# A change to a kernel

A Trainium2 kernel in raw Bass. Each change is traced through the code before it is run; then its result is given, and at the end why.

## The inputs

The reference program's inputs, by name, type and shape:

~~~text
L0_attn_x: float32 [8, 1024, 256]
L0_attn_ln_w: float32 [256]
L0_attn_ln_b: float32 [256]
L0_attn_in_proj_w: float32 [256, 1312]
L0_attn_conv_w: float32 [768, 4]
L0_attn_conv_b: float32 [768]
L0_attn_dt_bias: float32 [32]
L0_attn_A_log: float32 [32]
L0_attn_D_skip: float32 [32]
L0_attn_rms_w: float32 [512]
L0_attn_out_proj_w: float32 [512, 256]
L0_attn_mlp_w1: float32 [256, 1024]
L0_attn_mlp_b1: float32 [1024]
L0_attn_mlp_w2: float32 [1024, 256]
L0_attn_mlp_b2: float32 [256]
L0_ffn_w1_w: float32 [1024, 256]
L0_ffn_w1_s: float32 [1024]
L0_ffn_w2_w: float32 [1024, 256]
L0_ffn_w2_s: float32 [1024]
L0_ffn_h1_w: float32 [1024, 1024]
L0_ffn_h1_s: float32 [1024]
L0_ffn_h2_w: float32 [1024, 1024]
L0_ffn_h2_s: float32 [1024]
L0_ffn_w3_w: float32 [256, 1024]
L0_ffn_w3_s: float32 [256]
L0_c: float32 [8, 256]
L0_wmod: float32 [256, 1536]
~~~

## The kernel

This version passes the check below. Parts that the changes do not touch are left out, as marked.

~~~python
from contextlib import ExitStack
import concourse.bass as bass
from concourse import mybir
ALU = mybir.AluOpType
ACT = mybir.ActivationFunctionType
AX = mybir.AxisListType
F32 = mybir.dt.float32
F32R = mybir.dt.float32r
BF16 = mybir.dt.bfloat16
I32 = mybir.dt.int32
P = 128
B, L, D = 8, 1024, 256
HALF = 512
NU = L // HALF
NC = HALF // P
KD = D // P
NH, HD, DS = 32, 16, 128
DI = NH * HD
QI = DI // P
# ... lines 20 to 27 left out
NG = NH // G4
EPS = 1e-5
SERIES = 7
# ... lines 31 to 35 left out
class Handover:
    def __init__(self, sem, name, keys, slots, fills=1, uses=1, both=True):
        self.full_sems = [sem(f"{name}_full{i}") for i in range(slots)]
        self.free_sems = [sem(f"{name}_free{i}") for i in range(slots)] if both else None
        self.place = {k: (i % slots, i // slots) for i, k in enumerate(keys)}
        self.rounds = [len(range(i, len(keys), slots)) for i in range(slots)]
        self.fills, self.uses = fills, uses
        self.sems = self.full_sems + (self.free_sems or [])
    def slot(self, key):
        return self.place[key][0]
    def full(self, key):
        return self.full_sems[self.slot(key)]
    def free(self, key):
        return self.free_sems[self.slot(key)]
    def turn(self, b, key):
        s, n = self.place[key]
        return b * self.rounds[s] + n
    def filled(self, b, key):
        return (self.turn(b, key) + 1) * self.fills + START
    def filled_before(self, b, key):
        return self.turn(b, key) * self.fills + START
    def used(self, b, key):
        return (self.turn(b, key) + 1) * self.uses + START
    def used_before(self, b, key):
        return self.turn(b, key) * self.uses + START
class Count:
    def __init__(self, sem, name, per):
        self.sem, self.per = sem(name), per
        self.sems = [self.sem]
    def at(self, b, n):
        return b * self.per + n + START
class Steps(Count):
# ... lines 68 to 70 left out
    def mark(self, ins):
        ins.then_inc(self.sem, 1)
        self.n += 1
        return self.n
# ... lines 75 to 81 left out
        yield from ((u, "h1", m) for m in range(KF))
        yield from ((u, "h2", m) for m in range(KF))
        yield from ((u, "o", j) for j in range(NC // 2))
BLOCKS = B * NU
# ... lines 86 to 93 stand in the diff
LAST = (CHUNKS + 1) * NG + 1
NT_AT = (0, 1)
AFFINE_AT = (1, 2)
AL_AT = (0, 1)
DT_AT = 3
# ... lines 99 to 105 stand in the diff
WEXP_AT = 15
WV_AT = 12
DTW_AT = 19
DTW_READ_AT = 20
# ... lines 110 to 122 left out
def act_bank_order():
    for S in range(FIRST, LAST):
# ... lines 125 to 130 left out
        if j < BLOCKS:
            if n in NT_AT:
                yield ("nT", j, NT_AT.index(n))
            if n == DT_AT:
                yield ("dt", j)
            if n in CONV_AT:
                yield ("in", j, QI + CONV_AT.index(n))
# ... lines 138 to 160 left out
def build(nc, x, ln_w, ln_b, w_in, conv_w, conv_b, dt_bias, a_log, d_skip, rms_w, w_out, m1, b1, m2,
          b2, w1, s1, w2, s2, h1, sh1, h2, sh2, w3, s3, cT, wmod, out):
    top = ExitStack()
    with top:
# ... lines 165 to 176 left out
        s_fill, s_const = sem("pool_constants"), sem("dve_constants")
# ... lines 178 to 206 left out
def mixer(nc, ctx, sem, g):
    ident, ones, neg_half = g["ident"], g["ones"], g["neg_half"]
    mod_d, o1_d = g["mod_d"], g["o1_d"]
    s_fill, s_const = g["s_fill"], g["s_const"]
    lnw, lnb, b1c, b2r = (g[n] for n in ("lnw", "lnb", "b1c", "b2r"))
    def sb(name, shape, dt=F32):
        return ctx.enter_context(nc.sbuf_tensor(name, shape, dt))
    win = [sb(f"win{j}", [P, KD, ZX], F32R) for j in range(2)]
    wout = sb("wout", [P, QI, D])
    wdt = sb("wdt", [P, KD, NH])
    cw = sb("cw", [P, XM, TAPS])
    cb = sb("cb", [P, XM])
    rmsw = sb("rmsw", [P, QI])
    dtb = sb("dtb", [P, 1])
# ... lines 221 to 229 stand in the diff
    blocks, chunks = range(BLOCKS), range(CHUNKS)
    groups = [(q, i) for q in chunks for i in range(NG)]
    banks = Handover(sem, "bank", list(dve_bank_order()), 3)
    ebanks = Handover(sem, "ebank", list(act_bank_order()), 3)
# ... lines 234 to 241 stand in the diff
    c_ysq = Count(sem, "y_squared", 0)
    c_dx = Count(sem, "skip_made", 0)
    c_mean = Count(sem, "square_mean_made", 0)
    c_rms = Count(sem, "rms_made", 0)
# ... lines 246 to 250 left out
    c_norm = Count(sem, "norm_made", 0)
# ... lines 252 to 254 left out
    c_cum = Count(sem, "cum_parts_made", 0)
# ... lines 256 to 264 left out
    counts = [v for v in locals().values() if isinstance(v, (Handover, Count))]
    with ExitStack() as own:
        def tmp(name, shape, dt=F32):
            return own.enter_context(nc.sbuf_tensor(name, shape, dt))
        wm1 = [tmp(f"swm1{j}", [P, KD, FF], F32R) for j in range(2)]
        wm2 = [tmp(f"swm2{j}", [P, KF, D], F32R) for j in range(2)]
        stage = tmp("stage", [P, KD * ZX])
        ct = tmp("ct", [P, KD, B])
# ... lines 273 to 278 stand in the diff
        s_stage = sem("s_stage")
        s_split = sem("s_split")
        s_ct = sem("s_ct")
        s_silu = sem("s_silu")
# ... lines 283 to 286 left out
        splits = [(g["w_in"][:, 0:ZX].rearrange("(k p) n -> p k n", p=P), win, KD, ZX),
                  (g["w_out"].rearrange("(k p) n -> p k n", p=P), None, QI, D),
# ... lines 289 to 308 left out
        def _(act):
            vecs = [(lnw[:], rows(g["ln_w"], P)), (lnb[:], rows(g["ln_b"], P)),
# ... lines 311 to 313 left out
                    (wdt[:], g["w_in"][:, ZX:ZX + NH].rearrange("(k p) n -> p k n", p=P))]
            for c in range(NC):
                vecs.append((dtb[NH * c:NH * c + NH, :], rows(g["dt_bias"], NH)))
                vecs.append((nega[NH * c:NH * c + NH, :], rows(g["a_log"], NH)))
            for h in range(HQ):
                vecs.append((dsk[HD * h:HD * h + HD, :],
                             g["d_skip"].rearrange("(q h) -> h q", h=HQ)[h].partition_broadcast(HD)))
            with nc.allow_non_contiguous_dma(reason="a few small vectors"):
                for dst, src in vecs:
                    act.dma_start(dst, src).then_inc(s_vec, 16)
            act.wait_ge(s_ct, 32)
# ... lines 325 to 330 stand in the diff
            for j in range(3):
                for k in range(KD):
                    mm = pe.matmul(mp[:, j, :], ct[:, k, :], wm[:, k, j * 512:(j + 1) * 512],
                                   start=(k == 0), stop=(k == KD - 1))
            mm.then_inc(s_mod, 1)
        @block.vector
        def _(dve):
# ... lines 338 to 349 left out
            for i, j in enumerate((2, 5)):
                gp = mod_p[:, j * D:(j + 1) * D]
                dve.tensor_scalar(ga_a[:, 0, :], gp, 0.0, 2.0, ALU.is_ge, ALU.mult).then_inc(s_small, 1)
                dve.tensor_scalar(ga_a[:, 1, :], gp, -1.0, None, ALU.mult).then_inc(s_small, 1)
                dve.wait_ge(s_small, 5 * i + 2)
                dve.tensor_scalar(ga_a[:, 0, :], ga_a[:, 0, :], 1.0, None, ALU.subtract).then_inc(s_small, 1)
# ... lines 356 to 364 left out
            for i, (_, halves, k, n) in enumerate(splits):
                dve.wait_ge(s_stage, 16 * (i + 1))
                w = stage[:, 0:k * n].rearrange("p (k n) -> p k n", k=k)
                if i == 1:
                    dve.wait_ge(s_vec, 16)
                    for q in range(k):
                        last = dve.tensor_scalar(wout[:, q, :], w[:, q, :], rmsw[:, q:q + 1], None, ALU.mult)
                    last.then_inc(s_split, 2)
                    continue
                dve.tensor_copy(halves[0][:], w).then_inc(s_split, 1)
                dve.wait_ge(s_split, 2 * i + 1)
                dve.tensor_tensor(halves[1][:], w, halves[0][:].bitcast(F32), ALU.subtract).then_inc(s_split, 1)
        @block.gpsimd
# ... lines 378 to 418 stand in the diff
    rstd = sb("rstd", [P, NC])
    mneg = sb("mneg", [P, NC])
    nmean = sb("nmean", [P, NC])
# ... lines 422 to 428 left out
    ds_ = sb("ds_", [P, P])
    dsq = sb("dsq", [P, P])
    dser = sb("dser", [P, P])
# ... lines 432 to 439 stand in the diff
    dend = sb("dend", [P, P])
    dtw = [sb(f"dtw{r}", [P, 2, NC, NH]) for r in range(2)]
    dec = [sb(f"dec{r}", [P, NC, NH]) for r in range(2)]
# ... lines 443 to 446 left out
    ecs = [sb(f"ecs{j}", [P, QI, P]) for j in range(2)]
    yoff_s = sb("yoff_s", [P, QI, P])
    dx = sb("dx", [P, QI, P])
    yin_s = sb("yin_s", [P, QI, P])
    yg = sb("yg", [P, QI, P])
    ysq = sb("ysq", [P, QI, P])
# ... lines 453 to 455 left out
    sz = [sb(f"sz{r}", [P, QI, HALF]) for r in range(2)]
    xc = [sb(f"xc{r}", [P, XM, HALF]) for r in range(2)]
    with ExitStack() as own:
        bank = [own.enter_context(nc.psum_tensor(f"bank{j}", [P, 512], F32)) for j in range(3)]
        ebank = [own.enter_context(nc.psum_tensor(f"ebank{j}", [P, 512], F32)) for j in range(3)]
        yin = [own.enter_context(nc.psum_tensor(f"yin{j}", [P, QI, P], F32)) for j in range(2)]
# ... lines 462 to 466 left out
        def full(key):
            return ring(key).full(key)
# ... lines 469 to 472 left out
        def released(eng, key):
            eng.wait_ge(free(key), ring(key).used(0, key))
        def added(eng, q):
            eng.wait_ge(c_yread.sem, c_yread.at(0, q + 1))
            if has_off(q):
                released(eng, ("yoff", q))
# ... lines 479 to 483 left out
        def _(sp):
            def load(j):
                if j % NU == 0:
                    sp.dma_start(shsc[:], mod_d[j // NU, 0:2 * D].rearrange("(j d) -> j d", d=D)
                                 .partition_broadcast(P)).then_inc(h_shsc.full(j // NU), 16)
                sp.dma_start(xs[:], g["x"][j // NU, rows_of(j), :].rearrange("(c p) d -> p c d", p=P))\
                    .then_inc(h_x.full(j), 16)
# ... lines 491 to 517 stand in the diff
                    sp.dma_start(o1_d[(i - 1) // NU, rows_of(i - 1), :].rearrange("(c p) d -> p c d", p=P), o1[:])\
                        .then_inc(c_stored.sem, 16)
                if i + 1 < BLOCKS:
                    decay_left(i + 1)
# ... lines 522 to 530 stand in the diff
                        k = dst.shape[1] // g[name].shape[1]
                        sp.dma_start(dst.rearrange("(s p) (k n) -> s p k n", s=B, k=k)[b],
                                     g[name].rearrange("(k s p) n -> s p k n", k=k, s=B)[b]).then_inc(s_copy, 16)
            i = BLOCKS - 1
            released(sp, ("op", CHUNKS - 1))
            sp.dma_start(o1_d[i // NU, rows_of(i), :].rearrange("(c p) d -> p c d", p=P), o1[:])\
                .then_inc(c_stored.sem, 16)
            sp.wait_ge(c_stored.sem, c_stored.at(0, 16 * BLOCKS))
            sp.wait_ge(s_copy, 80 * B)
        @block.tensor
        def _(pe):
            def product(o, left, right, first=True, last=True):
                for n, (a, c) in enumerate(((0, 0), (0, 1), (1, 0))):
                    mm = pe.matmul(o, left[a], right[c], start=(first and n == 0), stop=(last and n == 2))
                return mm
# ... lines 546 to 548 left out
            def decay(q, i):
                key = ("eb", q, i)
                if i == 0:
                    pe.wait_ge(h_right.full(q), h_right.filled(0, q))
                    if q % NC == 0:
                        pe.wait_ge(h_left.full(q // NC), h_left.filled(0, q // NC))
                pe.matmul(fresh(key)[:], cleft[q // NC % 2][:, q % NC, :],
                          cright[q % 2][:, i // 2 * HQ + i % 2:(i // 2 + 1) * HQ:2, :], start=True, stop=True)\
                    .then_inc(full(key), 1)
            def intra(q, i):
                key = (q, i)
                if i == 0:
                    released(pe, ("bt", q))
# ... lines 562 to 564 left out
                for j in range(G4):
                    row = HD * 2 * j
                    mm = pe.matmul(yin[q % 2][row:row + 2 * HD, i // 2, :],
                                   xpad[q % 2][:, G4 * (i // 2) + j, i % 2, :, :].rearrange("s w d -> s (w d)"),
                                   mh[h_mh.slot(key)][:, j, :], start=(i % 2 == 0), stop=(i % 2 == 1),
                                   tile_position=(0, row))
                mm.then_inc(h_mh.free(key), 1)
            def state_decay(q):
# ... lines 573 to 579 stand in the diff
                key = ("op", q)
                pe.wait_ge(c_yg.sem, c_yg.at(0, q + 1))
                o = fresh(key)
                for f in range(QI):
                    pe.matmul(o[:, 0:D], yg[:, f, :], wout[:, f, :], start=(f == 0), stop=(f == QI - 1))
                pe.wait_ge(c_ysq.sem, c_ysq.at(0, q + 1))
                for f in range(QI):
                    mm = pe.matmul(o[:, D:D + 1], ysq[:, f, :], ones[:, 0:1], start=(f == 0), stop=(f == QI - 1))
                mm.then_inc(full(key), 1)
            def from_state(q):
                key = ("yoff", q)
                released(pe, ("st", q - 1))
                o = fresh(key)
                for f in range(QI):
                    mm = pe.matmul(o[:, f * P:(f + 1) * P], state[:, f * P:(f + 1) * P],
                                   xc[q // NC % 2][:, QI + 1, tokens(q)], start=True, stop=True)
                mm.then_inc(full(key), 1)
            def to_state(q):
                key = ("st", q)
                released(pe, ("bT", q))
                pe.matmul(fresh(key)[:], bt[q % 2][:], xw[q % 2][:], start=True, stop=True)\
                    .then_inc(full(key), 1)
            def x_by_token(q):
# ... lines 603 to 607 left out
                for f in range(QI):
                    mm = pe.transpose(o[:, f * P:(f + 1) * P], x_[:, f, tokens(q)], ident[:])
                mm.then_inc(full(key), 1)
            def b_by_token(q):
# ... lines 612 to 614 left out
                pe.matmul(o[:, 0:P], x_[:, QI, tokens(q)], x_[:, QI + 1, tokens(q)], start=True, stop=True)\
                    .then_inc(full(key), 1)
                key = ("bT", q)
                pe.transpose(fresh(key)[:, 0:P], x_[:, QI, tokens(q)], ident[:]).then_inc(full(key), 1)
            def transposes(j, k):
                key = ("nT", j, k)
                if k == 0:
                    pe.wait_ge(c_norm.sem, c_norm.at(0, j + 1))
                o = fresh(key)
                for c in range(NC):
                    mm = pe.transpose(o[:, c * P:(c + 1) * P], nrm[:, c, k * P:(k + 1) * P], ident[:])
                mm.then_inc(full(key), 1)
            def steps(j):
# ... lines 628 to 630 left out
                for c in range(NC):
                    for k in range(KD):
                        mm = pe.matmul(o[NH * c:NH * c + NH, 0:P], wdt[:, k, :], af[:, k, c * P:(c + 1) * P],
                                       start=(k == 0), stop=(k == KD - 1), tile_position=(0, NH * c))
                mm.then_inc(full(key), 1)
            def in_proj(j, m):
                key = ("in", j, m)
                o = fresh(key)
                for k in range(KD):
                    if m == QI:
                        pe.wait_ge(c_al.sem, c_al.at(0, KD * j + k + 1))
                    mm = product(o[:], [w[:, k, m * P:(m + 1) * P] for w in win], [a[:, k, :] for a in (ah, al)],
                                 k == 0, k == KD - 1)
                mm.then_inc(full(key), 1)
# ... lines 645 to 681 left out
        def _(act):
# ... lines 683 to 688 left out
            def normalise(j, turn):
# ... lines 690 to 696 left out
                ins.then_inc((c_first, c_norm)[turn].sem, 1)
# ... lines 698 to 712 left out
            def conv_in(j, m):
# ... lines 714 to 721 left out
                nc.scalar.activation(cin[:, m, TAPS - 1:], tile(key)[:], ACT.Copy).then_inc(free(key), 1)
            def keep_z(j, m):
# ... lines 724 to 727 left out
                nc.scalar.activation(sz[j % 2][:, m, :], tile(key)[:], ACT.Copy).then_inc(free(key), 1)
# ... lines 729 to 733 left out
            def weights(j):
                act.wait_ge(c_cum.sem, c_cum.at(0, j + 1))
# ... lines 736 to 738 left out
            def weights_by_token(j):
                key = ("dtw", j)
                made(act, key)
                if j >= 2:
                    last = NC * (j - 1) - 1
# ... lines 744 to 748 left out
            def b_by_token(q):
# ... lines 750 to 753 left out
                nc.scalar.activation(bt[q % 2][:], tile(key)[:, 0:P], ACT.Copy).then_inc(free(key), 1)
# ... lines 755 to 806 left out
        def _(pool):
# ... lines 808 to 815 left out
            def gated(q):
# ... lines 817 to 821 left out
                else:
                    pool.sem_inc(s_fill, 1)
# ... lines 824 to 840 left out
        def _(dve):
            taken = [0]
            def mark(ins):
                ins.then_inc(own_dve.sem, 1)
                taken[0] += 1
            def settled():
                dve.wait_ge(own_dve.sem, own_dve.at(0, taken[0]))
            def statistics(src):
                for c in range(NC):
                    last = dve.bn_stats(stats[:, c, :], src[:, c, :])
# ... lines 851 to 853 left out
                for c in range(NC):
                    last = dve.bn_aggr(mv[:, c, :], stats[:, c, :])
# ... lines 856 to 859 left out
            def layer_norms(j, part):
# ... lines 861 to 869 left out
                elif part == 2:
                    settled()
                    mark(dve.tensor_tensor(r[:], r[:], shsc[:, 0:1, :].to_broadcast([P, NC, D]), ALU.add))
# ... lines 873 to 875 left out
            def low(j, k):
                released(dve, ("nT", j, k))
                dve.tensor_tensor(al[:, k, :], af[:, k, :], ah[:, k, :].bitcast(F32), ALU.subtract)\
                    .then_inc(c_al.sem, 1)
            def chain(j, step):
                p_ = parts[j % 2]
                if step == 0:
                    dve.wait_ge(c_dexp.sem, c_dexp.at(0, j + 1))
                    mark(dve.tensor_scalar(dden[:], dexp[:], 2.0, None, ALU.add))
                    return
                settled()
                if step == 1:
                    mark(dve.reciprocal(dden[:], dden[:]))
                elif step == 2:
                    mark(dve.tensor_tensor(ds_[:], dexp[:], dden[:], ALU.mult))
                elif step == 3:
                    mark(dve.tensor_tensor(dsq[:], ds_[:], ds_[:], ALU.mult))
                elif step == 4:
                    mark(dve.tensor_scalar(dser[:], dsq[:], 1.0 / (2 * SERIES + 1), None, ALU.mult))
                elif step < SERIES + 4:
                    k = SERIES + 4 - step
                    mark(dve.scalar_tensor_tensor(out=dser[:], in0=dser[:], scalar=1.0 / (2 * k + 1), in1=dsq[:],
                                                  op0=ALU.add, op1=ALU.mult))
                elif step == SERIES + 4:
                    mark(dve.scalar_tensor_tensor(out=dser[:], in0=dser[:], scalar=1.0, in1=ds_[:],
                                                  op0=ALU.add, op1=ALU.mult))
                elif step == SERIES + 5:
                    mark(dve.scalar_tensor_tensor(out=dtv[:], in0=dser[:], scalar=2.0, in1=drelu[:],
                                                  op0=ALU.mult, op1=ALU.add))
                elif step == SERIES + 6:
                    mark(dve.tensor_scalar(da[:], dtv[:], nega[:], None, ALU.mult))
                elif step == SERIES + 7:
# ... lines 908 to 921 stand in the diff
                dve.tensor_tensor(wv[:], wexp[:], dtv[:], ALU.mult).then_inc(c_wv.sem, 1)
            def tap(j, m, t):
                key = ("in", j, QI + m)
                if t == 0:
                    released(dve, key)
                else:
                    dve.wait_ge(own_dve.sem, own_dve.at(0, tapped[0]))
                ins = dve.scalar_tensor_tensor(out=xc[j % 2][:, m, :], in0=cin[:, m, t:t + HALF],
                                               scalar=cw[:, m, t:t + 1], in1=xc[j % 2][:, m, :],
                                               op0=ALU.mult, op1=ALU.add)
                if t < TAPS - 2:
                    mark(ins)
# ... lines 934 to 944 left out
            def x_by_token(q):
                c, s, w_ = q % NC, q % 2, dtw[q // NC % 2]
                if c == 0:
                    released(dve, ("dtw", q // NC))
                key = ("xT", q)
                made(dve, key)
                xt = tile(key)[:].rearrange("s (h d) -> s h d", d=HD)
                dve.tensor_tensor(xpad[s][:].rearrange("s h w v d -> s h (w v) d")[:, :, 0::3, :],
                                  xt.rearrange("s (h w) d -> s h w d", w=2),
                                  w_[:, 0, c, :].rearrange("s (h w) -> s h w", w=2).unsqueeze(3)
                                  .to_broadcast([P, NH // 2, 2, HD]), ALU.mult)
                dve.tensor_tensor(xw[s][:].rearrange("s (h d) -> s h d", d=HD), xt,
# ... lines 957 to 971 left out
            def addends(q):
                last = (q, NG - 1)
                dve.wait_ge(h_mh.free(last), h_mh.used(0, last))
# ... lines 975 to 998 left out
            def new_state(q):
# ... lines 1000 to 1003 left out
                else:
                    s3 = state[:].rearrange("n (h d) -> n h d", d=HD)
                    released(dve, ("dtw", q // NC))
                    released(dve, ("st", q - 1))
                    mark(dve.tensor_tensor(s3, s3, dec[q // NC % 2][:, q % NC, :].unsqueeze(2)
                                           .to_broadcast([P, NH, HD]), ALU.mult))
# ... lines 1010 to 1013 left out
            for S in range(FIRST, LAST):
# ... lines 1015 to 1026 left out
                if i == 6 and has_chunk(q - 1):
                    square_mean(q - 1)
                if i == 7 and has_chunk(q - 1):
                    residual(q - 1)
# ... lines 1031 to 1039 stand in the diff
                        tap(j, *divmod(n - TAPS_FROM, TAPS - 1))
                    if n == TAIL_AT:
                        keep_tail(j)
                if j + 1 < BLOCKS and n in LN_AT:
                    layer_norms(j + 1, LN_AT.index(n))
MLP_BLOCKS = B * NU
# ... lines 1046 to 1054 left out
def mlp(nc, ctx, sem, g):
# ... lines 1056 to 1059 left out
    def sb(name, shape, dt=F32):
        return ctx.enter_context(nc.sbuf_tensor(name, shape, dt))
# ... lines 1062 to 1070 left out
    nrm = sb("mnrm", [P, NC, D])
# ... lines 1072 to 1081 left out
    blocks = range(MLP_BLOCKS)
    tiles = Handover(sem, "mtile", [(n, m) for n in blocks for m in range(KF)], 3)
    fronts = Handover(sem, "mfront", [(n, k) for n in blocks for k in range(KD)], 1)
    sums = [Handover(sem, f"msum{c}", list(blocks), 1) for c in range(NC)]
    h_o = Handover(sem, "mo1", list(blocks), 2, fills=16, both=False)
    h_x = Handover(sem, "mx", list(blocks), 2, fills=16, uses=16)
    h_gate = Handover(sem, "mgate", list(range(B)), 2, fills=16, both=False)
# ... lines 1089 to 1091 left out
    c_norm = Count(sem, "mnorm_made", 0)
# ... lines 1093 to 1110 left out
    with ExitStack() as own:
        tile = [own.enter_context(nc.psum_tensor(f"mtile{j}", [P, HALF], F32)) for j in range(3)]
        front = own.enter_context(nc.psum_tensor("mfront", [P, HALF], F32))
        acc = [own.enter_context(nc.psum_tensor(f"macc{c}", [P, 512], F32)) for c in range(NC)]
        block = own.enter_context(nc.Block())
        @block.sync
        def _(sp):
            start(sp, counts)
            def load(n):
                b, s = n // NU, n % 2
                if n >= 2:
                    sp.wait_ge(h_x.free(n), h_x.used_before(0, n))
                sp.dma_start(ob[s][:], o1_d[b, rows_of(n), :].rearrange("(c p) d -> p c d", p=P))\
                    .then_inc(h_o.full(n), 16)
                sp.dma_start(xb[s][:], g["x"][b, rows_of(n), :].rearrange("(c p) d -> p c d", p=P))\
                    .then_inc(h_x.full(n), 16)
                if n % NU == 0:
                    sp.dma_start(gate[b % 2][:], mod_d[b, 2 * D:3 * D].partition_broadcast(P))\
                        .then_inc(h_gate.full(b), 16)
# ... lines 1130 to 1151 left out
        def _(pe):
            def transposes(n, k):
                pe.wait_ge(c_norm.sem, c_norm.at(0, n + 1))
                pe.wait_ge(fronts.free((n, k)), fronts.used_before(0, (n, k)))
                for c in range(NC):
                    mm = pe.transpose(front[:, c * P:(c + 1) * P], nrm[:, c, k * P:(k + 1) * P], ident[:])
                mm.then_inc(fronts.full((n, k)), 1)
            def product(o, left, right, first, last):
                for t, (i, j) in enumerate(((0, 0), (0, 1), (1, 0))):
                    mm = pe.matmul(o, left[i], right[j], start=(first and t == 0), stop=(last and t == 2))
# ... lines 1162 to 1164 left out
            for n in blocks:
                for m in range(KF):
                    key = (n, m)
                    pe.wait_ge(tiles.free(key), tiles.used_before(0, key))
                    for k in range(KD):
# ... lines 1170 to 1173 left out
                        mm = product(tile[tiles.slot(key)][:], [w[:, k, m * P:(m + 1) * P] for w in wm1],
                                     [a[:, k, :] for a in (ah, al)], k == 0, k == KD - 1)
                    mm.then_inc(tiles.full(key), 1)
                for ks in (range(EARLY), range(EARLY, KF)):
                    for c in range(NC):
# ... lines 1179 to 1182 left out
                        for k in ks:
                            if c == 0:
                                pe.wait_ge(c_hl.sem, c_hl.at(0, KF * n + k + 1))
                            mm = product(acc[c][:, 0:D], [h[:, k, c * P:(c + 1) * P] for h in (hh, hl)],
                                         [w[:, k, :] for w in wm2], k == 0, k == KF - 1)
                        if ks[-1] == KF - 1:
                            mm.then_inc(sums[c].full(n), 1)
# ... lines 1190 to 1196 left out
        def _(act):
# ... lines 1198 to 1205 left out
            for n in blocks:
                for m in range(KF):
# ... lines 1208 to 1215 left out
                    for p in pieces_of(n, m):
# ... lines 1217 to 1220 left out
                        nc.scalar.activation(rounded[:], weight(i, o), ACT.Copy).then_inc(s_round, 1)
# ... lines 1222 to 1233 left out
        def _(dve):
            def variances(n):
                dve.wait_ge(h_o.full(n), h_o.filled(0, n))
                for c in range(NC):
                    last = dve.bn_stats(stats[:, c, :], ob[n % 2][:, c, :])
                last.then_inc(c_bn.sem, 1)
                dve.wait_ge(c_bn.sem, c_bn.at(0, 2 * n + 1))
                dve.sem_inc(s_const, 1)
                for c in range(NC):
                    last = dve.bn_aggr(mv[:, c, :], stats[:, c, :])
                last.then_inc(c_bn.sem, 1)
                dve.wait_ge(c_bn.sem, c_bn.at(0, 2 * n + 2))
                dve.tensor_scalar(var[:], mv[:, :, 1], EPS, None, ALU.add).then_inc(c_stat.sem, 1)
            def normalise(n):
                dve.wait_ge(c_rstd.sem, c_rstd.at(0, n + 1))
                for c in range(NC):
                    last = dve.tensor_scalar(nrm[:, c, :], ob[n % 2][:, c, :], mv[:, c, 0:1], rstd[:, c:c + 1],
                                             ALU.subtract, ALU.mult)
                last.then_inc(c_norm.sem, 1)
# ... lines 1253 to 1260 left out
            for n in blocks:
                s, b = n % 2, n // NU
                for m in range(KF):
# ... lines 1264 to 1268 left out
                    for p in pieces_of(n, m):
# ... lines 1270 to 1272 left out
                        dve.scalar_tensor_tensor(out=differs[:], in0=weight(*PIECES[p]), scalar=0.0,
                                                 in1=rounded[:].bitcast(F32), op0=ALU.add,
                                                 op1=ALU.not_equal, accum_out=count[:, p:p + 1]).then_inc(s_count, 1)
# ... lines 1276 to 1280 left out
                    if m == 1:
                        dve.wait_ge(c_norm.sem, c_norm.at(0, n + 1))
# ... lines 1283 to 1305 left out
def feed_forward(nc, ctx, sem, g):
    ident, ones, neg_half = g["ident"], g["ones"], g["neg_half"]
    mod_d, x1_d = g["mod_d"], g["x1_d"]
    s_fill, s_const = g["s_fill"], g["s_const"]
    def sb(name, shape, dt=F32):
        return ctx.enter_context(nc.sbuf_tensor(name, shape, dt))
# ... lines 1312 to 1323 left out
    banks = Handover(sem, "fbank", list(ffn_bank_order()), FFN_BANKS)
    fronts = Handover(sem, "front", [(u, k) for u in us for k in range(KD)], KD)
    xin = Handover(sem, "fx", list(us), 2, fills=16, uses=16)
# ... lines 1327 to 1330 left out
    c_norm = Count(sem, "fnorm_made", NU)
# ... lines 1332 to 1340 left out
    nrm = sb("fnrm", [P, NC, D])
# ... lines 1342 to 1348 left out
    with ExitStack() as own:
        bank = [own.enter_context(nc.psum_tensor(f"fbank{j}", [P, 512], F32)) for j in range(FFN_BANKS)]
        front = [own.enter_context(nc.psum_tensor(f"front{j}", [P, 512], F32)) for j in range(KD)]
        block = own.enter_context(nc.Block())
        @block.sync
        def _(sp):
            def load(b, u, row):
                sp.wait_ge(xin.free(u), xin.used_before(b, u))
                sp.sem_inc(s_passed, 1)
                sp.dma_start(fx[u][:], x1_d[row, u * HALF:(u + 1) * HALF, :].rearrange(
                    "(c p) d -> p c d", p=P)).then_inc(xin.full(u), 16)
                if u == 0:
                    with nc.allow_non_contiguous_dma(reason="two small vectors"):
                        sp.dma_start(csh[:], rows(mod_d[row, 3 * D:4 * D], P)).then_inc(c_mod.sem, 16)
                        sp.dma_start(csc[:], rows(mod_d[row, 4 * D:5 * D], P)).then_inc(c_mod.sem, 16)
# ... lines 1364 to 1384 left out
        def _(pe):
            def rows_of_batch(dt):
                def layer(b, u, name, w, halves, wait):
                    for m in range(KF):
                        key = (u, name, m)
                        pe.wait_ge(banks.free(key), banks.used_before(b, key))
                        for k in range(w.shape[1]):
                            if m == 0 and wait is not None:
                                pe.wait_ge(c_lo.sem, c_lo.at(b, wait + k + 1))
                            for n, h in enumerate(halves):
                                mm = pe.matmul(bank[banks.slot(key)][:], w[:, k, m * P:(m + 1) * P].bitcast(dt),
                                               h[:, k, :].bitcast(dt), start=(k + n == 0),
                                               stop=(k == w.shape[1] - 1 and n == 1))
                        mm.then_inc(banks.full(key), 1)
                def transposes(b, u):
                    pe.wait_ge(c_norm.sem, c_norm.at(b, u + 1))
                    for k in range(KD):
                        pe.wait_ge(fronts.free((u, k)), fronts.used_before(b, (u, k)))
                        for c in range(NC):
                            mm = pe.transpose(front[k][:, c * P:(c + 1) * P], nrm[:, c, k * P:(k + 1) * P], ident[:])
                        mm.then_inc(fronts.full((u, k)), 1)
                transposes(0, 0)
                with pe.Fori(0, B) as b:
                    for u in us:
                        pe.wait_ge(c_al.sem, c_al.at(b, u + 1))
                        for m in range(KF):
                            for name, w in (("a", ws[0]), ("g", ws[1])):
                                key = (u, name, m)
                                pe.wait_ge(banks.free(key), banks.used_before(b, key))
                                for k in range(KD):
                                    for n, h in enumerate((ah, al)):
                                        mm = pe.matmul(bank[banks.slot(key)][:],
                                                       w[:, k, m * P:(m + 1) * P].bitcast(dt), h[:, k, :].bitcast(dt),
                                                       start=(k + n == 0), stop=(k == KD - 1 and n == 1))
                                mm.then_inc(banks.full(key), 1)
# ... lines 1420 to 1423 left out
                        for j in range(NC // 2):
                            key = (u, "o", j)
                            pe.wait_ge(banks.free(key), banks.used_before(b, key))
                            for c in range(2 * j, 2 * j + 2):
                                for k in range(KF):
                                    if c == 0:
                                        pe.wait_ge(c_lo.sem, c_lo.at(b, at + 2 * KF + k + 1))
                                    for n, h in enumerate(hid[0]):
                                        mm = pe.matmul(bank[banks.slot(key)][:, (c % 2) * D:(c % 2 + 1) * D],
# ... lines 1433 to 1435 left out
                            mm.then_inc(banks.full(key), 1)
# ... lines 1437 to 1471 left out
        def _(pool):
# ... lines 1473 to 1475 left out
            def high(b, u):
                for k in range(KD):
                    pool.wait_ge(fronts.free((u, k)), fronts.used(b, (u, k)))
                pool.sem_inc(s_fill, 1)
# ... lines 1480 to 1482 left out
            with pool.Fori(0, B) as b:
                for u in us:
                    for i, name in enumerate(layers):
                        if i == 2:
                            high(*after_block(b, u))
                        for m in range(KF):
# ... lines 1489 to 1492 left out
                            pool.sem_inc(s_fill, 1)
# ... lines 1494 to 1496 left out
        def _(dve):
            def variances(b, u):
                dve.wait_ge(xin.full(u), xin.filled(b, u))
                for c in range(NC):
                    last = dve.bn_stats(stats[:, c, :], fx[u][:, c, :])
                last.then_inc(c_bn.sem, 1)
                dve.wait_ge(c_bn.sem, c_bn.at(b, 2 * u + 1))
                dve.sem_inc(s_const, 1)
                for c in range(NC):
                    last = dve.bn_aggr(mv[:, c, :], stats[:, c, :])
                last.then_inc(c_bn.sem, 1)
                dve.wait_ge(c_bn.sem, c_bn.at(b, 2 * u + 2))
                dve.tensor_scalar(var[:], mv[:, :, 1], EPS, None, ALU.add).then_inc(c_stat.sem, 1)
            def normalise(b, u):
                dve.wait_ge(c_rstd.sem, c_rstd.at(b, u + 1))
                for c in range(NC):
                    last = dve.tensor_scalar(nrm[:, c, :], fx[u][:, c, :], mv[:, c, 0:1], rstd[:, c:c + 1],
                                             ALU.subtract, ALU.mult)
                last.then_inc(c_norm.sem, 1)
            def front_low(b, u):
# ... lines 1517 to 1519 left out
                dve.tensor_tensor(al[:], af[:], ah[:].bitcast(F32), ALU.subtract).then_inc(c_al.sem, 1)
# ... lines 1521 to 1523 left out
            with dve.Fori(0, B) as b:
                for u in us:
# ... lines 1526 to 1528 left out
                    def low(i, m):
                        j = KF * i + m
                        dve.wait_ge(c_hi.sem, c_hi.at(b, 3 * KF * u + j + 1))
                        dve.tensor_tensor(hid[i % 2][1][:, m, :], hf[j % 3][:], hid[i % 2][0][:, m, :].bitcast(F32),
                                          ALU.subtract).then_inc(c_lo.sem, 1)
# ... lines 1534 to 1584 left out
~~~

## The check

Each version is built for the chip and then run in the instruction-level simulator with its race detector on. The run must end, and the outputs must be finite and agree with the reference within bounds. A version can fail by a data race, a semaphore race, a deadlock, NaN or inf, wrong values, a read of memory that it has not written, or a refusal by the build. The simulator fills memory that was never written with NaN and refuses most reads of bytes that still belong to an earlier tile.

## Change 1, to the kernel above

~~~diff
--- before.py
+++ after.py
@@ -86,8 +86,9 @@
 CHUNKS = BLOCKS * NC
 SPAN = NC * NG
 STRIP = 32
-LEFT = 99 + P // STRIP - 1
-NEVER = -30000.0
+LEFT = 2 * NH + 2 + P // STRIP - 1
+NEVER = -32768.0
+FILLED = 4
 LAG = 5
 MH = 7
 FIRST = -SPAN
@@ -99,7 +100,7 @@
 SOFTPLUS_AT = 4
 CHAIN_FROM = 1
 CHAIN_PER = 2
-CHAIN = SERIES + 13
+CHAIN = SERIES + 10
 CONV_AT = (5, 7, 9, 11, 13, 15)
 EVAC_AT = (6, 8, 10, 12, 14, 16)
 TAPS_FROM = 4
@@ -221,9 +222,9 @@
     nega = sb("nega", [P, 1])
     dsk = sb("dsk", [P, QI])
     tri = sb("tri", [P, P])
-    pick = sb("pick", [96, QI, P], BF16)
-    cleft = [sb(f"cleft{j}", [LEFT, NC, P], BF16) for j in range(2)]
-    cright = [sb(f"cright{j}", [LEFT, NH, P], BF16) for j in range(2)]
+    pick = sb("pick", [2 * NH, QI, P], F32R)
+    cleft = [sb(f"cleft{j}", [LEFT, NC, P], F32R) for j in range(2)]
+    cright = [sb(f"cright{j}", [LEFT, NH, P], F32R) for j in range(2)]
     state = sb("state", [P, DI])
     cin = sb("cin", [P, XM, TAPS - 1 + HALF])
     xpad = [sb(f"xpad{j}", [P, NH // 2, 2, 2, HD]) for j in range(2)]
@@ -234,8 +235,8 @@
     h_x = Handover(sem, "x", list(blocks), 1, fills=16, both=False)
     h_shsc = Handover(sem, "shsc", list(range(B)), 1, fills=16, both=False)
     h_mh = Handover(sem, "mh", groups, MH)
-    h_left = Handover(sem, "cleft", list(blocks), 2, fills=16 * 3 * NC, both=False)
-    h_right = Handover(sem, "cright", list(chunks), 2, fills=48, both=False)
+    h_left = Handover(sem, "cleft", list(blocks), 2, fills=16 * 2 * NC, both=False)
+    h_right = Handover(sem, "cright", list(chunks), 2, fills=32, both=False)
     c_yread = Count(sem, "yin_read", 0)
     c_yused = Count(sem, "addends_used", 0)
     c_yg = Count(sem, "y_gated", 0)
@@ -273,6 +274,9 @@
         wm = tmp("wm", [P, KD, 6 * D])
         mod = tmp("mod", [B, 6 * D])
         ga_a = tmp("ga_a", [B, 2, D])
+        pick_f = tmp("pick_f", [2 * NH, QI, P])
+        left_f = tmp("left_f", [LEFT, P])
+        right_f = tmp("right_f", [LEFT, NH, P])
         mp = own.enter_context(nc.psum_tensor("mp", [B, 3, 512], F32))
         s_vec = sem("s_vec")
         s_small = sem("s_small")
@@ -325,6 +329,11 @@
             nc.scalar.activation(ct[:], ct[:], ACT.Silu).then_inc(s_silu, 1)
             act.wait_ge(s_vec, 16 * len(vecs))
             nc.scalar.activation(nega[:], nega[:], ACT.Exp).then_inc(s_a, 1)
+            act.wait_ge(s_fill, FILLED)
+            nc.scalar.activation(pick[:], pick_f[:], ACT.Copy)
+            for j in range(2):
+                nc.scalar.activation(cleft[j][:], left_f[:].unsqueeze(1).to_broadcast([LEFT, NC, P]), ACT.Copy)
+                nc.scalar.activation(cright[j][:], right_f[:], ACT.Copy)
         @block.tensor
         def _(pe):
             pe.wait_ge(s_silu, 1)
@@ -378,41 +387,33 @@
         def _(pool):
             pool.memset(ident[:], 0.0)
             pool.memset(tri[:], 1.0)
-            pool.memset(pick[:], 0.0)
-            for j in range(2):
-                pool.memset(cleft[j][:], 1.0)
-                last = pool.memset(cright[j][:], 0.0)
-            last.then_inc(s_fill, 1)
+            pool.memset(pick_f[:], 0.0)
+            pool.memset(left_f[:], 1.0)
+            pool.memset(right_f[:], 0.0).then_inc(s_fill, 1)
             pool.wait_ge(s_fill, 1)
             pool.affine_select(out=ident[:], in_=ident[:], compare_op=ALU.not_equal, fill=1.0, base=0,
                                pattern=[[-1, P]], channel_multiplier=1)
             pool.affine_select(out=tri[:], in_=tri[:], compare_op=ALU.is_ge, fill=0.0, base=0,
-                               pattern=[[1, P]], channel_multiplier=-1).then_inc(s_fill, 1)
-            pool.wait_ge(s_fill, 2)
-            for j in range(3):
-                v = pick[:].rearrange("k q (h d) -> k (q h) d", d=HD)
+                               pattern=[[1, P]], channel_multiplier=-1)
+            v = left_f[2 * NH:LEFT, :]
+            pool.affine_select(out=v, in_=v, compare_op=ALU.is_ge, fill=0.0, base=STRIP,
+                               pattern=[[1, P]], channel_multiplier=-STRIP)
+            v = right_f[2 * NH:LEFT, :, :]
+            pool.affine_select(out=v, in_=v, compare_op=ALU.is_ge, fill=NEVER, base=STRIP,
+                               pattern=[[0, NH], [1, P]], channel_multiplier=-STRIP).then_inc(s_fill, 1)
+            for j in range(2):
+                pool.wait_ge(s_fill, 2 + j)
+                v = pick_f[:].rearrange("k q (h d) -> k (q h) d", d=HD)
                 pool.affine_select(out=v, in_=v, compare_op=ALU.not_equal, fill=1.0, base=-NH * j,
                                    pattern=[[-1, NH], [0, HD]], channel_multiplier=1)
-                for r in range(2):
-                    v = cright[r][0:96, :, :]
-                    last = pool.affine_select(out=v, in_=v, compare_op=ALU.not_equal, fill=-1.0,
-                                              base=-NH * j, pattern=[[-1, NH], [0, P]], channel_multiplier=1)
-                last.then_inc(s_fill, 1)
-                pool.wait_ge(s_fill, 3 + j)
-            for j in range(2):
-                v = cleft[j][96:LEFT, :, :]
-                pool.affine_select(out=v, in_=v, compare_op=ALU.is_ge, fill=0.0, base=(LEFT - 96 - 4) * STRIP,
-                                   pattern=[[0, NC], [1, P]], channel_multiplier=-STRIP)
-                v = cright[j][96:LEFT, :, :]
-                last = pool.affine_select(out=v, in_=v, compare_op=ALU.is_ge, fill=NEVER,
-                                          base=(LEFT - 96 - 4) * STRIP, pattern=[[0, NH], [1, P]],
-                                          channel_multiplier=-STRIP)
-            last.then_inc(s_fill, 1)
-            pool.wait_ge(s_fill, 6)
+                v = right_f[0:2 * NH, :, :]
+                pool.affine_select(out=v, in_=v, compare_op=ALU.not_equal, fill=-1.0, base=-NH * j,
+                                   pattern=[[-1, NH], [0, P]], channel_multiplier=1).then_inc(s_fill, 1)
+            pool.wait_ge(s_fill, FILLED)
     xs = sb("xs", [P, NC, D])
     shsc = sb("shsc", [P, 2, D])
     res = [sb(f"res{r}", [P, NC, D]) for r in range(3)]
-    nrm = sb("nrm", [P, NC, D])
+    nrm = xs
     stats = sb("stats", [P, NC, 6])
     mv = sb("mv", [P, NC, 2])
     var = sb("var", [P, NC])
@@ -432,8 +433,7 @@
     dtv = sb("dtv", [P, P])
     da = dden
     cum = sb("cum", [P, P])
-    crest = sb("crest", [P, 2, P])
-    parts = [sb(f"parts{r}", [P, 3, P], BF16) for r in range(2)]
+    parts = [sb(f"parts{r}", [P, 2, P], F32R) for r in range(2)]
     wexp = sb("wexp", [P, P])
     wv = sb("wv", [P, P])
     cend = sb("cend", [P, 1])
@@ -491,27 +491,28 @@
             def decay_right(q):
                 if q >= 2:
                     made(sp, ("eb", q - 2, NG - 1))
-                for j in range(3):
-                    sp.dma_start(cright[q % 2][96 + j:97 + j, :, :],
-                                 parts[q // NC % 2][NH * (q % NC):NH * (q % NC) + NH, j, :])\
+                for j in range(2):
+                    sp.dma_start(cright[q % 2][2 * NH + j:2 * NH + j + 1, :, :].bitcast(F32),
+                                 parts[q // NC % 2][NH * (q % NC):NH * (q % NC) + NH, j, :].bitcast(F32))\
                         .then_inc(h_right.full(q), 16)
             def decay_left(j):
                 sp.wait_ge(c_cum.sem, c_cum.at(0, j + 1))
                 if j >= 2:
                     made(sp, ("ec", NC * j - NC - 1))
                 for c in range(NC):
-                    for r in range(3):
-                        sp.dma_start(cleft[j % 2][NH * r:NH * (r + 1), c, :],
-                                     parts[j % 2][NH * c:NH * (c + 1), r, :]).then_inc(h_left.full(j), 16)
+                    for r in range(2):
+                        sp.dma_start(cleft[j % 2][NH * r:NH * (r + 1), c, :].bitcast(F32),
+                                     parts[j % 2][NH * c:NH * (c + 1), r, :].bitcast(F32)).then_inc(h_left.full(j), 16)
             load(0)
-            for j in range(2):
-                sp.wait_ge(c_norm.sem, c_norm.at(0, j + 1))
-                load(j + 1)
-                if j == 0:
-                    decay_left(0)
-                    decay_right(0)
+            released(sp, ("nT", 0, KD - 1))
+            load(1)
+            decay_left(0)
+            decay_right(0)
             for i in blocks:
                 decay_right(NC * i + 1)
+                if i + 2 < BLOCKS:
+                    released(sp, ("nT", i + 1, KD - 1))
+                    load(i + 2)
                 decay_right(NC * i + 2)
                 if i:
                     released(sp, ("op", NC * i - 1))
@@ -522,9 +523,6 @@
                 decay_right(NC * i + 3)
                 if i + 1 < BLOCKS:
                     decay_right(NC * i + 4)
-                if i + 3 < BLOCKS:
-                    sp.wait_ge(c_norm.sem, c_norm.at(0, i + 3))
-                    load(i + 3)
                 if i % NU == 0:
                     b = i // NU
                     for name, dst in zip(("w1", "w2", "h1", "h2", "w3"), g["ffn_d"]):
@@ -573,7 +571,7 @@
                 key = ("ec", q)
                 o = fresh(key)
                 for f in range(QI):
-                    mm = pe.matmul(o[:, f * P:(f + 1) * P], pick[:, f, :], cleft[q // NC % 2][0:96, q % NC, :],
+                    mm = pe.matmul(o[:, f * P:(f + 1) * P], pick[:, f, :], cleft[q // NC % 2][0:2 * NH, q % NC, :],
                                    start=True, stop=True)
                 mm.then_inc(full(key), 1)
             def project(q):
@@ -908,14 +906,9 @@
                     mark(dve.tensor_tensor_scan(cum[:], ones[:], da[:], 0.0, ALU.mult, ALU.add))
                 elif step == SERIES + 8:
                     mark(dve.tensor_copy(p_[:, 0, :], cum[:]))
-                elif step == SERIES + 9:
-                    mark(dve.tensor_tensor(crest[:, 0, :], cum[:], p_[:, 0, :], ALU.subtract))
-                elif step == SERIES + 10:
-                    mark(dve.tensor_copy(p_[:, 1, :], crest[:, 0, :]))
-                elif step == SERIES + 11:
-                    mark(dve.tensor_tensor(crest[:, 1, :], crest[:, 0, :], p_[:, 1, :], ALU.subtract))
                 else:
-                    dve.tensor_copy(p_[:, 2, :], crest[:, 1, :]).then_inc(c_cum.sem, 1)
+                    dve.tensor_tensor(p_[:, 1, :], cum[:], p_[:, 0, :].bitcast(F32), ALU.subtract)\
+                        .then_inc(c_cum.sem, 1)
             def weights(j):
                 dve.wait_ge(c_wexp.sem, c_wexp.at(0, j + 1))
                 dve.tensor_scalar(dend[:], ident[:], cend[:], None, ALU.mult)
@@ -1031,9 +1024,9 @@
                 if j < BLOCKS:
                     if n in AL_AT:
                         low(j, AL_AT.index(n))
-                    if 0 <= n - CHAIN_FROM < CHAIN // CHAIN_PER:
-                        for step in range(CHAIN_PER):
-                            chain(j, CHAIN_PER * (n - CHAIN_FROM) + step)
+                    for step in range(CHAIN_PER * (n - CHAIN_FROM), CHAIN_PER * (n - CHAIN_FROM + 1)):
+                        if 0 <= step < CHAIN:
+                            chain(j, step)
                     if n == WV_AT:
                         weights(j)
                     if 0 <= n - TAPS_FROM < XM * (TAPS - 1):
~~~

### Trace

**Step 1. Hunks in order.**
- Constants: `LEFT` goes from 102 to 64+2+4-1 = 69; `NEVER` = -32768; `FILLED` = 4.
- `CHAIN` goes from 20 to 17.
- `pick` [64,4,128], `cleft` [69,4,128] x2 and `cright` [69,32,128] x2 go from BF16 to F32R.
- `h_left` fills become 128, `h_right` fills become 32.
- New temporaries `pick_f`, `left_f`, `right_f`.
- ACT setup: wait `s_fill >= 4`, then five Copy activations into `pick`, `cleft`, `cright`.
- Pool setup: memsets and selects move to the temporaries; `s_fill` ends at 4 instead of 6.
- `nrm = xs`.
- `crest` is removed; `parts` becomes [128,2,128] F32R.
- `decay_right` issues 2 DMAs to rows 64 and 65; `decay_left` issues 2 per chunk; loads are gated by `released(sp, ("nT", ...))`.
- The old `load(i + 3)` is removed.
- `state_decay` reads `cleft[0:64]`.
- `chain` makes two parts.
- The chain loop guard changes.

**Step 2. Handover counts.** `decay_left` issues 4 x 2 DMAs x 16 = 128 = `16 * 2 * NC`. `decay_right` issues 2 x 16 = 32. Both match.

**Step 3. Chain loop.** n = 1 gives steps 0 and 1; n = 9 gives 16 and 17, and 17 is dropped. Step 15 copies `cum` into `p_[:, 0, :]` with `mark`. Step 16 calls `settled()`, subtracts, and increments `c_cum` once. Every step 0 to 16 runs once per block, earlier than before. `dexp` is still guarded by `c_dexp`.

**Step 4. Pool order and `s_fill`.** The last memset gives 1 and the wait on 1 follows. Four selects then touch `ident`, `tri`, `left_f[64:69]` and `right_f[64:69]`, which are disjoint; the last gives 2. For j = 0: wait 2, selects on `pick_f` and `right_f[0:64]`, giving 3. For j = 1: wait 3, the same bytes again, giving 4. Each rewrite has a wait in front of it. ACT's wait on 4 is met only by the last select. Later lines show `pool.sem_inc(s_fill, 1)` with no printed wait; any other wait on `s_fill` lies in left-out lines.

**Step 5. Values of the strip rows.** With local row r in `v = left_f[64:69]`, the test is 32 + t - 32r >= 0.
- Rows 0 and 1 are true for all t, so `cleft` rows 64 and 65 stay 1, matching the two DMA rows of `cright`.
- Rows 2, 3, 4 are 1 for t >= 32, 64, 96.
- The old form had base (102-96-4) x 32 = 64, three ones rows, then the thresholds 32, 64, 96. The thresholds agree.
- In `right_f`, rows 2 to 4 hold `NEVER` below the same thresholds; -32768 is a power of two, so rounding leaves it unchanged.
- Rows 0 to 63 get -1 at p = h and p = h + 32, and `pick_f` gets 1 there.

Together these sum hi and lo as intended.

**Step 6. Ordering of the ACT copies.** They carry no `then_inc`. Their readers, and the DMAs that overwrite rows 0 to 65, sit in the next block. The old Pool writes to `cleft` and `cright` also crossed that boundary, but behind `pool.wait_ge(s_fill, 6)`. Does the block end drain ACT before `xs`, `res` and the rest reuse the freed temporaries? The printed DVE splits end on an increment of `s_split` with no printed final wait, and the block's handling is left out. This stays open as a possible race.

**Step 7. `nrm = xs`.** ACT's `normalise` has two turns (`c_first`, `c_norm`), and the lines that name its operands are left out. The printed accesses are PE `transposes(j, k)` reading `nrm` after `c_norm >= j+1`, and `load` writing `xs`.
- `load(1)` waits for release of ("nT",0,1). That release follows the PE's `full` increment on its last transpose, and the k = 0 transposes come earlier in PE program order.
- i = 0 waits for ("nT",1,1) and loads 2; i = 13 waits for ("nT",14,1) and loads 15. Every block is loaded once.

The release also follows `c_norm`, so it is stronger than the removed wait `c_norm.at(0, i + 3)`. Write-after-read on `xs` closes on that line.

**Step 8. `shsc` and deadlock.** `load(2)` also overwrites `shsc`. Its reader `layer_norms(1, part 2)` precedes `c_norm` for block 1, which precedes ("nT",1,1), so it is covered.

Can SP stall PE? At i = 0, SP issues `decay_right(1)`, then waits for ("nT",1,1). `NT_AT = (0, 1)` places those transposes at the start of a span, during which block 0's chunks begin; `FIRST = -SPAN` suggests block j is prepared one span ahead. At that point the decay matmuls need from SP only chunk 0's `cright` and block 0's `cleft`, which have been issued. `layer_norms(2)` later in that span needs `load(2)`, which is issued by then. No cycle follows from the printed lines; `LN_AT` is left out.

**Step 9. Space per partition.**

| Buffer | Old | New |
|---|---|---|
| `cright` | 16 KiB | 32 KiB |
| `cleft` | 2 KiB | 4 KiB |
| `pick` | 1 KiB | 2 KiB |
| `parts` | 1.5 KiB | 2 KiB |
| `crest` | 1 KiB | 0 |
| `nrm` | 4 KiB | 0 |

The main phase grows by 14.5 KiB. Setup grows by 19 KiB plus 18.5 KiB of temporaries. `ZX`, `FF`, `XM`, `mh`, `af`, `ah` and `al` are left out, so the total cannot be formed. The alias in step 7 shows the budget is tight.

**Step 10. Operand legality.**
- The matmuls pair F32R with F32R, with K = 69 and K = 64 from partition 0, and write whole-bank outputs from partition 0. The moving free size is 4 x 128 = 512.
- DVE writes F32R in `tensor_copy` and `tensor_tensor`, of the same form as `halves[0]`, `halves[1]`.
- The DMA page of the Trainium skill states that a float32r destination always casts and that casts are SWDGE only. Both sides of each SP DMA are `.bitcast(F32)`, so no cast is requested.
- Whether the build accepts F32R matmul operands written by an F32 DMA, or ACT Copy into F32R from a step-0 broadcast input, the Trainium skill does not say.

**Step 11. Accuracy.** `cum` is split into hi (F32R) and a remainder, which replaces three bf16 parts. The `win` products use the same two-part scheme. The F32R precision is not stated, so a small loss in the decay exponent is possible but not shown.

**Step 12. Weighing.** No printed line yields a certain fault. The possible ones, in order of being met, are a build refusal on space or on F32R operands, the unsignalled ACT copies at the block boundary, and the in-place `nrm`. The riskiest new access is `load(i + 2)` overwriting `xs` while it serves as `nrm`, closed by `released(sp, ("nT", i + 1, KD - 1))`. The forecast is a pass, with a build refusal as the main alternative.

Verdict before the run: it passes the check (chance of passing: 57 in 100).

### Result

The version failed with a data race.

~~~text
RaceCondition: Serialization hazard (Pool instruction with Q7 core 4 reading SBUF partitions 64-79 then Pool instruction with Q7 core 0 reading SBUF partitions 64-79): the earlier instruction is Pool instruction #12 and engine Pool is only synchronized with Pool instructions through #9 when the current instruction issues; two Q7 cores both reading, or both writing, the same 16 SBUF partitions at the same time can corrupt data and hang the Pool engine (seen on trn2 hardware). Make the Pool engine wait for the earlier instruction's completion before it issues the current one.
Earlier instruction:
I-237 :  PL TensorScalarAffineSelect out=[dt.float32@tri_set:[[128, 128], [1, 128]]] in=[R[Pool_zero], dt.float32@tri_set:[[128, 128], [1, 128]]] base=0 pattern=[[1, 128]] channel_multiplier=-1 compare_op=AluOpType.is_ge fill_value=nan 
Current instruction:
I-238 :  PL TensorScalarAffineSelect out=[dt.float32@left_f_set+8192:[[128, 5], [1, 128]]] in=[R[Pool_zero], dt.float32@left_f_set+8192:[[128, 5], [1, 128]]] base=32 pattern=[[1, 128]] channel_multiplier=-32 compare_op=AluOpType.is_ge fill_value=nan 
~~~

## Trying a fix

The message names two Pool instructions on partitions 64-79. The earlier, #12, is the select on `tri[:]`: it starts at partition 0, so its core 4 reads 64-79. The current one is the select on `left_f[2 * NH:LEFT, :]`: it starts at partition 64, so its core 0 reads them. Pool is synchronized only through #9, since the last wait is for `s_fill` at 1. The change removed the increment and wait that followed the `tri` select. Disjoint tensors do not help, because the clash is over partitions. A repair must complete the `tri` select before the first select from partition 64, which also covers `ident`. The `right_f` select that follows uses the same start, hence the same core. The return to partition 0 already has a wait, whose count must move up by one, as must `FILLED`.

~~~diff
--- before.py
+++ after.py
@@ -89,5 +89,5 @@
 LEFT = 2 * NH + 2 + P // STRIP - 1
 NEVER = -32768.0
-FILLED = 4
+FILLED = 5
 LAG = 5
 MH = 7
@@ -395,5 +395,6 @@
                                pattern=[[-1, P]], channel_multiplier=1)
             pool.affine_select(out=tri[:], in_=tri[:], compare_op=ALU.is_ge, fill=0.0, base=0,
-                               pattern=[[1, P]], channel_multiplier=-1)
+                               pattern=[[1, P]], channel_multiplier=-1).then_inc(s_fill, 1)
+            pool.wait_ge(s_fill, 2)
             v = left_f[2 * NH:LEFT, :]
             pool.affine_select(out=v, in_=v, compare_op=ALU.is_ge, fill=0.0, base=STRIP,
@@ -403,5 +404,5 @@
                                pattern=[[0, NH], [1, P]], channel_multiplier=-STRIP).then_inc(s_fill, 1)
             for j in range(2):
-                pool.wait_ge(s_fill, 2 + j)
+                pool.wait_ge(s_fill, 3 + j)
                 v = pick_f[:].rearrange("k q (h d) -> k (q h) d", d=HD)
                 pool.affine_select(out=v, in_=v, compare_op=ALU.not_equal, fill=1.0, base=-NH * j,
~~~

The `tri` select gives 2 and is awaited before core 0 touches partition 64. The `right_f` strip select gives 3, and the loop waits for 3 and 4 and ends at 5, the new `FILLED`, which ACT and Pool both await. No memory is added. Left-out waits on `s_fill` are a small risk. The larger one is a second fault hidden so far: the unsignalled ACT copies at the block's end, or `nrm` sharing `xs`. A pass is somewhat more likely. Chance of passing: 69 in 100.

The patched version passed the check.

The pass confirms that a wait between the `tri` select and the strip selects clears the hazard; the patched version was not run on a chip. It is a real ordering and cures the fault, giving up only the overlap of those selects. "A repair must complete the `tri` select before" is too strong: strip selects placed ahead of `ident`, with a wait after them, would also separate the two. No printed place needs the same mending.

## Why change 1 failed

The rule is the message's own: two cores may not both read, or both write, the same 16 partitions at once, whatever the tensors. The Trainium skill, GPSIMD Engine Reference, says that consecutive Pool instructions are no barrier between cores. Before the change, `pool.wait_ge(s_fill, 2)` followed the `tri` select, and the selects from partition 96 stood behind `pool.wait_ge(s_fill, 3 + j)`.

The trace in hindsight. Step 4 went wrong: "Four selects then touch `ident`, `tri`, `left_f[64:69]` and `right_f[64:69]`, which are disjoint". The tensors are disjoint, but the step assumed that this suffices on Pool and never listed the wait removed after the `tri` select. The diff showed both that removal and selects starting at 64 directly behind selects starting at 0. The old selects from 96 had a wait on each side, for 5 and for 6. Step 12 inherited the miss.

Two smaller errors: step 10's "whole-bank outputs" and free size 512 fit `decay` but not `state_decay`, which writes 128 columns per matmul. Step 3's "earlier than before" holds only for the final chain step; steps 0 to 15 keep their `n`. The counts in steps 2 and 9 hold.

The unsignalled ACT copies of step 6 and `nrm = xs` remain in the patched version, which built and passed. The build refusal named as the main alternative did not come.

To carry over. When Pool instructions are added, reordered or moved to another start partition, or a wait between them is dropped, compare the start partitions and partition ranges of all those with no completion wait between them, not only their tensors. Here an instruction starting at partition 64 needed a wait on the completion of an earlier one that started at 0 and covered the same partitions.
